# A change to a kernel

A Trainium2 kernel in raw Bass. Each change is traced through the code before it is run; then its result is given, and at the end why.

## The inputs

The reference program's inputs, by name, type and shape:

~~~text
x: float32 [32, 56, 256]
ctx_2048: float32 [32, 1500, 256]
mask_BxS2_ik0: int32 [32, 1500]
g_xattn: float32 [1]
g_ffn: float32 [1]
L0_xattn_Wq: float32 [256, 256]
L0_xattn_bq: float32 [256]
L0_xattn_Wk: float32 [256, 256]
L0_xattn_bk: float32 [256]
L0_xattn_Wv: float32 [256, 256]
L0_xattn_bv: float32 [256]
L0_xattn_Wo: float32 [256, 256]
L0_xattn_bo: float32 [256]
L0_xattn_ln_gamma: float32 [256]
L0_xattn_ln_beta: float32 [256]
L0_xattn_residual_scale: float32 []
L0_ffn_w_router: float32 [256, 8]
L0_ffn_w_fc: float32 [8, 256, 256]
L0_ffn_w_proj: float32 [8, 256, 256]
~~~

## The kernel

This version passes the check below. Parts that the changes do not touch are left out, as marked.

~~~python
import concourse.bass as bass
from concourse import mybir
from contextlib import ExitStack
B, S, D, T = 32, 56, 256, 1500
NH, HD = 16, 16
P = 128
KD = D // P
TC = 125
GC = 4
TG = TC * GC
NG = T // TG
NC = NG * GC
TOK = B * S
NT = TOK // P
NP = B // 2
PW = 2 * S
PG = 2 * NG
PC = 2 * NC
RT = 12
ST = 4
HS = NH // ST
HW = HS * HD
NE = 8
FT = 256
NF = TOK // FT
VW = HD + 1
PB = 6
# ... lines 28 to 34 stand in the diff
BIG = 3.0e38
# ... lines 36 to 42 stand in the diff
    AX = mybir.AxisListType
    with ExitStack() as ctx:
        def sem(name):
            return ctx.enter_context(nc.semaphore(name))
        def sb(name, shape, dt=fp32, scope=ctx):
            return scope.enter_context(nc.sbuf_tensor(name, shape, dt))
        def plain(ap):
            return ap.bitcast(fp32)
        def wait(eng, s, value):
            if not isinstance(value, int) or value > 0:
                eng.wait_ge(s, value)
        def step(f, e):
            return f * NE + e if isinstance(f, int) else None
        yT_hi = sb("yT_hi", [P, KD, TOK], fp32r)
        yT_lo = sb("yT_lo", [P, KD, TOK], fp32r)
        we_hi = sb("we_hi", [P, NW, KD, D], fp32r)
        we_lo = sb("we_lo", [P, NW, KD, D], fp32r)
        w_raw = sb("w_raw", [P, KD, D])
        wo = sb("wo", [P, KD, D])
# ... lines 62 to 68 stand in the diff
        tg = sb("tg", [P, 2])
        rs = sb("rs", [P, 1])
        held = [sb(f"held_{i}", [P, 1]) for i in range(3)]
        xq = sb("xq", [P, D])
        xn = sb("xn", [P, D])
        xr = sb("xr", [P, D])
# ... lines 75 to 84 stand in the diff
        var_e = [sb(f"var_e_{i}", [P, 1]) for i in range(3)]
        rstd = [sb(f"rstd_{i}", [P, 1]) for i in range(3)]
        att = ExitStack()
        wk_hi = sb("wk_hi", [P, KD, D], fp32r, scope=att)
# ... lines 89 to 129 left out
        ffn.close()
        sc_ps = ctx.enter_context(nc.psum_tensor("sc_ps", [P, 4, 512], fp32))
# ... lines 132 to 140 stand in the diff
        mask_in = sem("mask_in")
        wk_in = sem("wk_in")
# ... lines 143 to 161 left out
        k_lo = sem("k_lo")
        v_evac = sem("v_evac")
        q_step = sem("q_step")
        q_ready = sem("q_ready")
        scores_done = sem("scores_done")
        exp_done = sem("exp_done")
# ... lines 168 to 175 stand in the diff
        xT_done = sem("xT_done")
        qp_done = sem("qp_done")
# ... lines 178 to 185 stand in the diff
        op_done = sem("op_done")
        dlt_evac = sem("dlt_evac")
# ... lines 188 to 191 left out
        yt_done = sem("yt_done")
        yhi_done = sem("yhi_done")
        ylo_done = sem("ylo_done")
# ... lines 195 to 203 left out
        acc_in = [sem(f"acc_in{i}") for i in range(3)]
# ... lines 205 to 217 left out
        def _(sp):
            sp.dma_start(raw[:, 0, :, :], a["ctxT"][0]).then_inc(raw_in[0], 16)
            sp.dma_start(cst[:, :], a["cst"]).then_inc(cst_in, 16)
            sp.dma_start(wv[:, :, :], a["wv"]).then_inc(wv_in, 16)
            sp.dma_start(mask_i[0:TC, :], a["mask"]).then_inc(mask_in, 16)
            sp.dma_start(raw[:, 1, :, :], a["ctxT"][1]).then_inc(raw_in[1], 16)
            sp.dma_start(wr[:, :, :], a["wr"]).then_inc(wr_split, 16)
            sp.dma_start(wo[:, :, :], a["wo"]).then_inc(wo_in, 16)
# ... lines 226 to 252 stand in the diff
                sp.dma_start(out[:, 2 * f:2 * f + 2, :], acc[:, 2 * f:2 * f + 2, :]).then_inc(out_done, 16)
            sp.wait_ge(out_done, 16 * NF)
        @block.gpsimd
        def _(pool):
# ... lines 257 to 259 left out
            def inv_std(ln, i):
                pool.wait_ge(var_done[ln], i + 1)
                pool.tensor_tensor(rstd[ln][0:PW, :], var_e[ln][0:PW, :], mhalf[0:PW, :], ALU.pow)\
                    .then_inc(rstd_done[ln], 1)
            def x_plus_beta(i):
                pool.wait_ge(xr_in, 16 * i + 16)
                pool.tensor_tensor(xr[0:PW, :], xr[0:PW, :], bet[0:PW, :], ALU.add).then_inc(xb_done, 1)
            def expert_lo(i):
# ... lines 268 to 277 stand in the diff
                    inv_std(2, i - 1)
# ... lines 279 to 287 stand in the diff
                    at = step(f, e)
# ... lines 289 to 301 stand in the diff
            def mm3(ps, w_h, w_l, m_h, m_l, first, last):
                pe.matmul(ps, w_h, m_h, start=first, stop=False)
                pe.matmul(ps, w_h, m_l, start=False, stop=False)
                return pe.matmul(ps, w_l, m_h, start=False, stop=last)
            def k_proj(n, m, s, side=None):
# ... lines 307 to 312 left out
                for k in range(KD):
                    last = mm3(k_ps[:, m, 0:TG], wk_hi[:, k, ws], wk_lo[:, k, ws], c_hi[:, s, k, :], c_lo[:, s, k, :],
                               k == 0, k == KD - 1)
                last.then_inc(kproj_done, 1)
            def v_proj(n, half, s):
# ... lines 318 to 320 left out
                for j in range(2):
                    cs = slice((2 * half + j) * TC, (2 * half + j + 1) * TC)
                    for k in range(KD):
                        last = mm3(v_bank[0:TC, j * D:(j + 1) * D], c_hi[:, s, k, cs], c_lo[:, s, k, cs],
                                   wv_hi[:, k, :], wv_lo[:, k, :], k == 0, k == KD - 1)
                last.then_inc(vproj_done, 1)
# ... lines 327 to 337 stand in the diff
                else:
                    pe.wait_ge(kpart_done, 2 * (n - 1) + half + 1)
                    pe.wait_ge(vpart_done, 2 * (n - 1) + half + 1)
                k_rows = slice(part * HW, (part + 1) * HW)
# ... lines 342 to 362 left out
            def scores(i, c):
# ... lines 364 to 371 left out
                for m in range(KD):
                    for term, (k, q) in enumerate(((kh, q_hi), (kh, q_lo), (kl, q_hi))):
                        for r in range(2):
                            rows = slice(r * HW, (r + 1) * HW)
                            last = pe.matmul(sc_ps[0:TC, 2 * (c % 2) + r, m * HS * S:(m + 1) * HS * S],
                                             k[rows, g % 2, m, cs], q[rows, b, m, :, :], start=term == 0, stop=term == 2)
                last.then_inc(scores_done, 1)
            def pv(i, c):
# ... lines 380 to 385 left out
                for h in range(NH):
                    col, q = divmod(h, ST)
                    at = (h // HS % 2 * KD + h // (2 * HS)) * HS + h % HS
                    last = pe.matmul(o_ps[q * 32:q * 32 + VW, col * S:(col + 1) * S], vst[0:TC, c // GC % 2, c % GC, h, :],
# ... lines 390 to 420 stand in the diff
                both = logit_ps[part][:, t * 2 * NE:(t + 1) * 2 * NE]
                pe.matmul(both, yT_hi[:, 0, ts], wr_2[:, 0, :, :], start=True, stop=False, skip_group_check=True)
                for k in range(KD):
# ... lines 424 to 435 stand in the diff
                    more = not (final and q == PG - 1)
                    if first and q == 1:
                        pe.wait_ge(o_clear, 1)
# ... lines 439 to 446 stand in the diff
                    if first and q == 0:
                        pe.wait_ge(v_evac, 2)
                    scores(i, c + 1)
                    if not more:
                        pe.wait_ge(ylo_done, NP - 1)
                        pe.wait_ge(wr_split, 18)
                        pe.wait_ge(k_lo, KD * B * NG)
                        for t in range(RT):
# ... lines 455 to 475 stand in the diff
            x_transpose(0, first_side)
            pe.wait_ge(wq_in, 16)
            q_proj(0, first_side)
            pe.wait_ge(wlo_done, 1)
            k_proj(0, 0, 0)
            k_proj(0, 1, 0)
# ... lines 482 to 493 stand in the diff
                for m in range(KD):
                    ws = slice(m * P, (m + 1) * P)
                    for k in range(KD):
                        last = mm3(sc_ps[:, e % 2, m * FT:(m + 1) * FT], we_hi[:, 2 * e, k, ws], we_lo[:, 2 * e, k, ws],
                                   yT_hi[:, k, bass.ds(f * FT, FT)], yT_lo[:, k, bass.ds(f * FT, FT)], k == 0, k == KD - 1)
                last.then_inc(fc_done, 1)
            def proj(f, e):
# ... lines 501 to 503 left out
                for t in range(2):
                    ts = slice(t * P, (t + 1) * P)
                    for k in range(KD):
                        last = mm3(sc_ps[:, 2 + e % 2, t * D:(t + 1) * D], h_hi[:, e % NB, k, ts], h_lo[:, e % NB, k, ts],
                                   we_hi[:, 2 * e + 1, k, :], we_lo[:, 2 * e + 1, k, :], k == 0, k == KD - 1)
                last.then_inc(y2_done, 1)
            def experts(f, first=False):
                for e in range(NE):
# ... lines 512 to 529 stand in the diff
            pe.wait_ge(welo_done, NW)
            pe.wait_ge(exp_done, B * NC - 1)
            fc(0, 0)
            for d in range(GC, 0, -1):
# ... lines 534 to 540 stand in the diff
        @block.scalar
        def _(act):
# ... lines 543 to 547 left out
            def ctx_high(n, s, count):
# ... lines 549 to 551 left out
                act.activation(c_hi[:, s, :, :], raw[:, s, :, :], ACT.Copy).then_inc(ctx_hi, 1)
            def exps(i, c):
                n = i * PC + c
                act.wait_ge(scores_done, n + 1)
                wait(act, pv_done, n - PB + 1)
# ... lines 557 to 575 stand in the diff
                act.dma_start(w_raw[:, :, :], a["we"][bass.ds(i, 1)].squeeze(0)).then_inc(wraw_in, 16)
            def expert_hi(i):
                act.wait_ge(wraw_in, 16 * i + 16)
                act.activation(we_hi[:, bass.ds(i, 1), :, :].squeeze(1), w_raw[:, :, :], ACT.Copy).then_inc(wehi_done, 1)
            def load_xq(i):
                wait(act, xn_done, i)
                act.dma_start(xq[0:PW, :], a["x"][bass.ds(i * PW, PW), :]).then_inc(xq_in, 16)
            def load_xr(i):
                wait(act, x1_done, i)
                act.dma_start(xr[0:PW, :], a["x"][bass.ds(i * PW, PW), :]).then_inc(xr_in, 16)
            def store_x1(i):
                act.wait_ge(x1_done, i + 1)
                act.dma_start(x1_dram[bass.ds(i * PW, PW), :], x1[0:PW, :]).then_inc(x1_out, 16)
            def second_of_two(part):
# ... lines 590 to 600 stand in the diff
                        load_xr(i)
                        if not final:
# ... lines 603 to 615 stand in the diff
                        k_hi_evac(i * PG + q + 1, half, (q + 1) % 2)
                    if half == 0:
                        exps(i, 2 * u + 1)
                    if u == 1:
                        expert_hi(i)
                    if u == 11 and final:
                        second_of_two(0)
# ... lines 623 to 636 left out
            for m in range(KD):
# ... lines 638 to 646 stand in the diff
                    at = step(f, e)
                    act.wait_ge(fc_done, u + 1)
                    if not (first and e < 2):
                        act.wait_ge(sq_done, u - 1)
                    act.activation(h_relu[:, e % 2, :, :], sc_ps[:, e % 2, :].rearrange("p (m n) -> p m n", m=KD),
                                   ACT.Relu).then_inc(relu_done, 1)
                    act.wait_ge(sq_done, u + 1)
# ... lines 654 to 670 stand in the diff
        def _(dve):
# ... lines 672 to 676 left out
            def statistics(ln, i, src):
                dve.bn_stats(st6[ln][0:PW, :], src[0:PW, :]).then_inc(ln_step[ln], 1)
                dve.wait_ge(ln_step[ln], 2 * i + 1)
                dve.memset(held[ln][:, :], 0.0)
                dve.bn_aggr(mv[ln][0:PW, :], st6[ln][0:PW, :]).then_inc(ln_step[ln], 1)
                dve.wait_ge(ln_step[ln], 2 * i + 2)
# ... lines 683 to 688 stand in the diff
                dve.wait_ge(k_hi, KD * n + m + 1)
                dve.scalar_tensor_tensor(kl[:, s, m, :], k_ps[:, m, 0:TG], bk[:, m:m + 1], plain(kh[:, s, m, :]),
                                         ALU.add, ALU.subtract).then_inc(k_lo, 1)
# ... lines 692 to 695 left out
            def v_evac_step(n, half, s):
                v_bank = first_v[half] if isinstance(n, int) and n == 0 else v_ps
                dve.wait_ge(vproj_done, 2 * n + half + 1)
                wait(dve, pv_done, (n - 2) * GC + 2 * half + 2)
                shape = [TC, 2, NH, HD]
                dve.tensor_tensor(vst[0:TC, s, 2 * half:2 * half + 2, :, 0:HD],
# ... lines 702 to 709 stand in the diff
            def q_split(i, b):
                n = 2 * i + b
                src = qT[:, :, b * S:(b + 1) * S]
                dve.wait_ge(qT_done, i + 1)
                wait(dve, q_ready, 2 * n)
                dve.tensor_copy(q_rnd[:, :, :], src).then_inc(q_step, 1)
                dve.wait_ge(q_step, 2 * n + 1)
                dve.tensor_tensor(q_rem[:, :, :], src, plain(q_rnd[:, :, :]), ALU.subtract).then_inc(q_step, 1)
            def q_high(i, b):
                n = 2 * i + b
                dve.wait_ge(q_step, 2 * n + 2)
                wait(dve, scores_done, NC * (n - 1))
                q_diagonal(q_hi, b, plain(q_rnd[:, :, :]))
            def q_low(i, b):
                dve.wait_ge(q_step, 2 * (2 * i + b) + 2)
                q_diagonal(q_lo, b, q_rem[:, :, :])
            def q_diagonal(dst, b, part):
                shape = [P, KD, HS, S]
                dve.tensor_tensor(dst[:, b, :, :, :], part.unsqueeze(2).to_broadcast(shape),
                                  hmask[:, :].unsqueeze(1).unsqueeze(3).to_broadcast(shape), ALU.mult).then_inc(q_ready, 1)
            def o_evac_step(i, b):
                dve.wait_ge(pv_done, NC * (2 * i + b + 1))
                if b == 0:
# ... lines 733 to 755 stand in the diff
                statistics(1, i, dlt)
            def x_after(i):
                normalised(1, i, dlt, dlt).then_inc(x1_step, 1)
                dve.wait_ge(x1_step, 2 * i + 1)
                dve.tensor_tensor(dlt[0:PW, :], dlt[0:PW, :], gam[0:PW, :], ALU.mult).then_inc(x1_step, 1)
                dve.wait_ge(x1_step, 2 * i + 2)
                dve.wait_ge(xb_done, i + 1)
                wait(dve, x1_out, 16 * i)
                dve.tensor_tensor(x1[0:PW, :], dlt[0:PW, :], xr[0:PW, :], ALU.add).then_inc(x1_done, 1)
            def x_after_statistics(i):
                dve.wait_ge(x1_done, i + 1)
# ... lines 767 to 773 stand in the diff
                shape = [P, t1 - t0, NE]
                revs = rev_e[:, :].unsqueeze(1).to_broadcast(shape)
                return t0, t1, revs, (lambda b: b[:, t0:t1].unsqueeze(2).to_broadcast(shape))
            def route_largest(part, top, pick):
# ... lines 778 to 804 left out
            def clip(i, c):
# ... lines 806 to 873 stand in the diff
            dve.wait_ge(xq_in, 16)
            statistics(0, 0, xq)
            normalised(0, 0, xn, xq).then_inc(xn_done, 1)
# ... lines 877 to 883 left out
            q_split(0, 0)
            q_high(0, 0)
            q_low(0, 0)
            dve.wait_ge(mask_in, 16)
# ... lines 888 to 894 stand in the diff
                v_evac_step(0, half, 0)
            dve.memset(o_ps[:, :], 0.0).then_inc(o_clear, 1)
            dve.memset(held[0][:, :], 0.0).then_inc(ylo_done, 1)
# ... lines 898 to 906 left out
            dve.wait_ge(wr_split, 17)
# ... lines 908 to 916 stand in the diff
                for t in range(2):
# ... lines 918 to 923 left out
            def experts(f, first=False):
                for e in range(NE):
                    u = f * NE + e
                    dve.wait_ge(relu_done, u + 1)
                    if not (first and e < 2):
                        dve.wait_ge(hlo_done, u - 1)
                    r = h_relu[:, e % 2, :, :]
                    dve.tensor_tensor(h_sq[:, e % 2, :, :], r, r, ALU.mult).then_inc(sq_done, 1)
                    if e >= 2:
                        accumulate(f, e - 2)
                    elif not first:
                        accumulate(f - 1, NE - 2 + e)
                    beside_experts(step(f, e))
            def beside_experts(at):
# ... lines 938 to 972 stand in the diff
def kernel(x, ctx_2048, mask_BxS2_ik0, g_xattn, g_ffn, L0_xattn_Wq, L0_xattn_bq, L0_xattn_Wk, L0_xattn_bk,
           L0_xattn_Wv, L0_xattn_bv, L0_xattn_Wo, L0_xattn_bo, L0_xattn_ln_gamma, L0_xattn_ln_beta,
           L0_xattn_residual_scale, L0_ffn_w_router, L0_ffn_w_fc, L0_ffn_w_proj):
    import numpy as np
# ... lines 977 to 985 left out
    wo = np.ascontiguousarray(np.asarray(L0_xattn_Wo).T.reshape(KD, 2, ST, HD, D).transpose(2, 1, 3, 0, 4))
    r = np.arange(P)
    arrays = {
# ... lines 989 to 991 left out
        "wk": rows(np.asarray(L0_xattn_Wk).T), "wv": rows(np.asarray(L0_xattn_Wv).T), "wq": rows(np.asarray(L0_xattn_Wq).T),
        "wo": wo.reshape(P, KD, D), "wr": rows(L0_ffn_w_router),
        "we": np.ascontiguousarray(np.stack([rows(L0_ffn_w_fc), rows(L0_ffn_w_proj)], 1).reshape(NW, P, KD, D)),
        "rows": np.concatenate([row(v) for v in (L0_xattn_bv, L0_xattn_bo, L0_xattn_ln_gamma, L0_xattn_ln_beta,
# ... lines 996 to 1002 stand in the diff
    }
    nc = bacc.Bacc("TRN2", target_bir_lowering=False, num_devices=1)
    args = {k: nc.dram_tensor(f"in_{k}", v.shape, mybir.dt.from_np(v.dtype), kind="ExternalInput").ap()
# ... lines 1006 to 1012 stand in the diff
~~~

## The check

Each version is built for the chip and then run in the instruction-level simulator with its race detector on. The run must end, and the outputs must be finite and agree with the reference within bounds. A version can fail by a data race, a semaphore race, a deadlock, NaN or inf, wrong values, a read of memory that it has not written, or a refusal by the build. The simulator fills memory that was never written with NaN and refuses most reads of bytes that still belong to an earlier tile.

## Change 1, to the kernel above

~~~diff
--- before.py
+++ after.py
@@ -28,7 +28,7 @@
 UN = PC // 2
 NW = 2 * NE
 NB = 4
-CST = (P, P, NE, HS, KD, KD)
+CST = (P, NE, HS, KD, KD)
 EPS = 1e-5
 EXP_HI = 5.184705528587072e21
 EXP_LO = 1.9287498479639178e-22
@@ -36,7 +36,7 @@
 FAR = 1.0e30
 SCALE = HD ** -0.5
 RES_SCALE_MAX = 0.3
-def gated_cross_attention_moe(nc, a, x1_dram, out):
+def gated_cross_attention_moe(nc, a, x1_dram, sums_dram, inv_dram, out):
     fp32, fp32r, i32 = mybir.dt.float32, mybir.dt.float32r, mybir.dt.int32
     ALU = mybir.AluOpType
     ACT = mybir.ActivationFunctionType
@@ -62,7 +62,7 @@
         wr = sb("wr", [P, KD, NE])
         wr_2 = sb("wr_2", [P, KD, 2, NE], fp32r)
         cst = sb("cst", [P, sum(CST)])
-        ident, sumsel, rev_e, hmask, bk, bq = (cst[:, sum(CST[:i]):sum(CST[:i + 1])] for i in range(len(CST)))
+        ident, rev_e, hmask, bk, bq = (cst[:, sum(CST[:i]):sum(CST[:i + 1])] for i in range(len(CST)))
         rowv = sb("rowv", [P, 4 * D + 3])
         bv, bo, gam, bet = (rowv[:, i * D:(i + 1) * D] for i in range(4))
         gates = rowv[:, 4 * D:4 * D + 3]
@@ -75,10 +75,8 @@
         dlt = sb("dlt", [P, D])
         x1 = sb("x1", [P, D])
         ctxo = sb("ctxo", [P, ST, PW])
-        sum_hi = sb("sum_hi", [P, ST, PW], fp32r)
-        sum_lo = sb("sum_lo", [P, ST, PW], fp32r)
-        sumsel_r = sb("sumsel_r", [P, P], fp32r)
         rec = sb("rec", [P, ST, PW])
+        sums = sb("sums", [ST * ST * PW // HD, HD])
         mhalf = sb("mhalf", [P, 1])
         st6 = [sb(f"st6_{i}", [P, 6]) for i in range(3)]
         mv = [sb(f"mv_{i}", [P, 2]) for i in range(3)]
@@ -132,9 +130,9 @@
         k_ps = ctx.enter_context(nc.psum_tensor("k_ps", [P, KD, 512], fp32))
         v_ps = ctx.enter_context(nc.psum_tensor("v_ps", [P, 512], fp32))
         o_ps = ctx.enter_context(nc.psum_tensor("o_ps", [P, 512], fp32))
-        side_ps = k_ps[:, 0, :]
-        logit_ps = [k_ps[:, 1, :], o_ps[:, :]]
-        first_side = sc_ps[:, 0, :]
+        side_ps = [k_ps[:, 1, 0:KD * PW], k_ps[:, 1, KD * PW:512]]
+        logit_ps = [k_ps[:, 0, :], o_ps[:, :]]
+        first_side = sc_ps[:, 0, 0:KD * PW]
         first_v = [v_ps[:, :], sc_ps[:, 3, :]]
         cst_in = sem("cst_in")
         row_in = sem("row_in")
@@ -168,8 +166,6 @@
         clip_done = sem("clip_done")
         pv_done = sem("pv_done")
         o_evac = sem("o_evac")
-        sum_split = sem("sum_split")
-        sel_done = sem("sel_done")
         xq_in = sem("xq_in")
         xn_done = sem("xn_done")
         xt_done = sem("xt_done")
@@ -178,8 +174,10 @@
         qT_done = sem("qT_done")
         xr_in = sem("xr_in")
         xb_done = sem("xb_done")
-        sum_done = sem("sum_done")
-        sum_evac = sem("sum_evac")
+        sums_out = sem("sums_out")
+        sums_in = sem("sums_in")
+        inv_out = sem("inv_out")
+        inv_in = sem("inv_in")
         rec_done = sem("rec_done")
         norm_done = sem("norm_done")
         packed = sem("packed")
@@ -226,27 +224,45 @@
             def load_group(n, s):
                 wait(sp, ctx_split, KD * (n - 1))
                 sp.dma_start(raw[:, s, :, :], a["ctxT"][bass.ds(n, 1)].squeeze(0)).then_inc(raw_in[s], 16)
+            def gather_sums(i):
+                sp.wait_ge(o_evac, 2 * i + 2)
+                sp.dma_start(sums_dram, ctxo[HD:P:32, :, :].rearrange("q c n -> q (c n)")).then_inc(sums_out, 16)
+                sp.wait_ge(sums_out, 16 * (i + 1))
+                sp.dma_start(sums[:, :], sums_dram.rearrange("q (j k) -> (q j) k", k=HD)).then_inc(sums_in, 16)
+            def spread_inverses(i):
+                sp.wait_ge(rec_done, i + 1)
+                sp.dma_start(inv_dram.rearrange("q (j k) -> (q j) k", k=HD), sums[:, :]).then_inc(inv_out, 16)
+                sp.wait_ge(inv_out, 16 * (i + 1))
+                wait(sp, op_done, i)
+                for q in range(ST):
+                    sp.dma_start(rec[q * 32:(q + 1) * 32, :, :].rearrange("p c n -> p (c n)"),
+                                 inv_dram[q:q + 1, :].squeeze(0).partition_broadcast(32)).then_inc(inv_in, 16)
             def pack(i):
                 sp.wait_ge(norm_done, i + 1)
                 for q in range(ST):
                     sp.dma_start(rec[q * 32 + HD:q * 32 + 2 * HD, 0:ST:2, :],
                                  rec[q * 32:q * 32 + HD, 1:ST:2, :]).then_inc(packed, 16)
+            def pair(i):
+                for q in range(PG):
+                    if q == 4:
+                        gather_sums(i - 1)
+                    load_group(i * PG + q, q % 2)
+                    if q == 4:
+                        spread_inverses(i - 1)
+                pack(i - 1)
             for n in range(2, PG):
                 load_group(n, n % 2)
-            for q in range(PG):
-                load_group(PG + q, q % 2)
+            pair(1)
             with sp.Fori(2, NP) as i:
-                for q in range(PG):
-                    load_group(i * PG + q, q % 2)
-                    if q == 0:
-                        pack(i - 2)
-            pack(NP - 2)
+                pair(i)
             sp.wait_ge(pv_done, B * NC)
+            gather_sums(NP - 1)
             for part, (t0, t1, pairs) in enumerate(((0, 2, NP - 1), (2, RT, NP - 1), (RT, NT, NP))):
                 sp.wait_ge(x1_out, 16 * pairs)
                 sp.dma_start(acc[:, t0:t1, :], x1_dram[t0 * P:t1 * P, :].rearrange("(t p) d -> p t d", p=P))\
                     .then_inc(acc_in[part], 16)
-                if part == 0:
+                if part == 1:
+                    spread_inverses(NP - 1)
                     pack(NP - 1)
             for f in range(NF):
                 sp.wait_ge(acc_done, 2 * NE * (f + 1))
@@ -268,10 +284,12 @@
                 pool.wait_ge(wehi_done, i + 1)
                 pool.tensor_tensor(we_lo[:, bass.ds(i, 1), :, :].squeeze(1), w_raw[:, :, :],
                                    plain(we_hi[:, bass.ds(i, 1), :, :].squeeze(1)), ALU.subtract).then_inc(welo_done, 1)
-            def pair(i, first=False, final=False):
+            def pair(i, first=False, late=False):
                 expert_lo(i)
-                if not final:
+                if first:
                     inv_std(0, i + 1)
+                if not late:
+                    inv_std(0, i + 2)
                 if not first:
                     x_plus_beta(i - 1)
                     inv_std(1, i - 1)
@@ -279,9 +297,10 @@
             inv_std(0, 0)
             pool.wait_ge(scale_done, 4)
             pair(0, first=True)
-            with pool.Fori(1, NP - 1) as i:
+            with pool.Fori(1, NP - 2) as i:
                 pair(i)
-            pair(NP - 1, final=True)
+            pair(NP - 2, late=True)
+            pair(NP - 1, late=True)
             def h_low(f):
                 for e in range(NE):
                     u = f * NE + e
@@ -289,13 +308,14 @@
                     pool.wait_ge(hhi_done, u + 1)
                     pool.tensor_tensor(h_lo[:, e % NB, :, :], h_sq[:, e % 2, :, :], plain(h_hi[:, e % NB, :, :]),
                                        ALU.subtract).then_inc(hlo_done, 1)
-                    if at == 5:
+                    if at == 7:
                         x_plus_beta(NP - 1)
                         inv_std(1, NP - 1)
-                    if at == 6:
+                    if at == 8:
                         inv_std(2, NP - 1)
             h_low(0)
-            with pool.Fori(1, NF) as f:
+            h_low(1)
+            with pool.Fori(2, NF) as f:
                 h_low(f)
         @block.tensor
         def _(pe):
@@ -327,11 +347,11 @@
             def kv_terms(s, k):
                 return ((wk_hi, c_hi[:, s, k, :]), (wk_hi, c_lo[:, s, k, :]), (wk_lo, c_hi[:, s, k, :])), \
                        ((c_hi[:, s, k, :], wv_hi), (c_hi[:, s, k, :], wv_lo), (c_lo[:, s, k, :], wv_hi))
-            def kv_part(n, half, s, part, side=None):
+            def kv_part(n, half, s, part, freed=()):
                 if part == 0:
                     if half == 0:
                         pe.wait_ge(ctx_split, KD * (n + 1))
-                    if side:
+                    for side in freed:
                         wait(pe, *side)
                     wait(pe, k_lo, KD * (n - 1) + half + 1)
                     wait(pe, v_evac, 2 * n + half)
@@ -390,31 +410,27 @@
                                      prob[0:TC, c % PB, at * S:(at + 1) * S], start=(c % NC == 0 and col == 0),
                                      stop=(c % NC == NC - 1), skip_group_check=True)
                 last.then_inc(pv_done, 1)
-            def x_transpose(i, bank=side_ps):
+            def x_transpose(i, bank=side_ps[0]):
                 pe.wait_ge(xn_done, i + 1)
                 for k in range(KD):
                     last = pe.transpose(bank[:, k * PW:(k + 1) * PW], xn[0:PW, k * P:(k + 1) * P], ident[0:PW, 0:PW])
                 last.then_inc(xt_done, 1)
-            def q_proj(i, bank=side_ps):
+            def q_proj(i, bank=side_ps[0]):
                 pe.wait_ge(xT_done, i + 1)
                 for m in range(KD):
                     for k in range(KD):
                         last = pe.matmul(bank[:, m * PW:(m + 1) * PW], wq[:, k, m * P:(m + 1) * P], xnT[:, k, :],
                                          start=(k == 0), stop=(k == KD - 1))
                 last.then_inc(qp_done, 1)
-            def spread_sums(i):
-                pe.wait_ge(sum_split, 4 * i + 4)
-                pe.matmul(side_ps[:, 0:ST * PW], sumsel_r[:, :], sum_hi[:, :, :], start=True, stop=False)
-                pe.matmul(side_ps[:, 0:ST * PW], sumsel_r[:, :], sum_lo[:, :, :], start=False, stop=True).then_inc(sum_done, 1)
             def out_proj(i):
                 pe.wait_ge(packed, 16 * ST * (i + 1))
                 for k in range(KD):
-                    last = pe.matmul(side_ps[0:PW, 0:D], rec[:, 2 * k, :], wo[:, k, :], start=(k == 0), stop=(k == KD - 1))
+                    last = pe.matmul(side_ps[1][0:PW, 0:D], rec[:, 2 * k, :], wo[:, k, :], start=(k == 0), stop=(k == KD - 1))
                 last.then_inc(op_done, 1)
             def y_transpose(i):
                 pe.wait_ge(y_done, i + 1)
                 for k in range(KD):
-                    last = pe.transpose(side_ps[:, k * PW:(k + 1) * PW], dlt[0:PW, k * P:(k + 1) * P], ident[0:PW, 0:PW])
+                    last = pe.transpose(side_ps[1][:, k * PW:(k + 1) * PW], dlt[0:PW, k * P:(k + 1) * P], ident[0:PW, 0:PW])
                 last.then_inc(yt_done, 1)
             def router(part, t):
                 ts = slice(t * P, (t + 1) * P)
@@ -424,12 +440,18 @@
                     pe.matmul(both[:, 0:NE], yT_lo[:, k, ts], wr_2[:, k, 0, :], start=False, stop=False, skip_group_check=True)
                 pe.matmul(both, yT_hi[:, 1, ts], wr_2[:, 1, :, :], start=False, stop=True, skip_group_check=True)\
                     .then_inc(lg_done, 1)
-            def pair(i, first=False, final=False):
-                freed = {}
+            def pair(i):
+                first, late, final = i == 0, i >= NP - 2, i == NP - 1
+                freed = {3: [], 5: []}
                 if not first:
-                    freed.update({0: (ylo_done, i), 2: (sum_evac, i), 8: (dlt_evac, i)})
+                    freed[3].append((dlt_evac, i))
+                    freed[5].append((ylo_done, i + 1))
                 if not final:
-                    freed.update({4: (xT_done, i + 2), 6: (qT_done, i + 2)})
+                    freed[3].append((qT_done, i + 2))
+                if not late:
+                    freed[5].append((xT_done, i + 3))
+                if first:
+                    freed[1] = [(xT_done, 2)]
                 for q in range(PG):
                     n = i * PG + q + 1
                     c, slot = GC * q, (q + 1) % 2
@@ -439,8 +461,9 @@
                     if not (first and q == 0):
                         for d in range(GC, 0, -1):
                             pv(*((i, c - d) if q > 0 else (i - 1, PC - d)))
+                    beside_pv(i, q, first, late, final)
                     if more:
-                        kv_part(n, 0, slot, 0, freed.get(2 * q))
+                        kv_part(n, 0, slot, 0)
                     scores(i, c)
                     if more:
                         kv_part(n, 0, slot, 1)
@@ -455,21 +478,21 @@
                             router(0, t)
                     scores(i, c + 2)
                     if more:
-                        kv_part(n, 1, slot, 0)
-                        pe.wait_ge(k_lo, KD * n + 1)
-                    beside_scores(i, q, first, final)
+                        kv_part(n, 1, slot, 0, freed.get(q, ()))
                     scores(i, c + 3)
                     if more:
                         kv_part(n, 1, slot, 1)
-            def beside_scores(i, q, first, final):
-                if q == 0 and not first:
-                    spread_sums(i - 1)
-                if q == 1 and not final:
-                    x_transpose(i + 1)
-                if q == 2 and not final:
+            def beside_pv(i, q, first, late, final):
+                if q in (3, 5) or (first and q == 1):
+                    pe.wait_ge(k_lo, KD * (i * PG + q + 1))
+                if first and q == 1:
+                    x_transpose(1)
+                if q == 3 and not final:
                     q_proj(i + 1)
                 if q == 3 and not first:
                     out_proj(i - 1)
+                if q == 5 and not late:
+                    x_transpose(i + 2)
                 if q == 5 and not first:
                     y_transpose(i - 1)
             pe.wait_ge(cst_in, 16)
@@ -482,12 +505,10 @@
             pe.wait_ge(wlo_done, 2)
             for half in range(2):
                 v_proj(0, half, 0)
-            pair(0, first=True)
+            pair(0)
             pe.wait_ge(wo_in, 16)
-            pe.wait_ge(sel_done, 1)
-            for i in range(1, NP - 1):
+            for i in range(1, NP):
                 pair(i)
-            pair(NP - 1, final=True)
             def fc(f, e):
                 u = f * NE + e
                 wait(pe, relu_done, u - 1)
@@ -512,18 +533,16 @@
                     at = step(f, e)
                     if not (first and e == 0):
                         fc(f, e)
-                    if at == 1:
-                        pe.wait_ge(ylo_done, NP)
-                        spread_sums(NP - 1)
                     if e >= 2:
                         proj(f, e - 2)
                     elif not first:
                         proj(f - 1, NE - 2 + e)
-                    if at == 5:
+                    if at == 7:
+                        pe.wait_ge(ylo_done, NP)
                         out_proj(NP - 1)
-                    if at == 9:
+                    if at == 11:
                         y_transpose(NP - 1)
-                    if at == 12:
+                    if at == 14:
                         pe.wait_ge(ylo_done, NP + 1)
                         for t in range(RT, NT):
                             router(1, t)
@@ -534,7 +553,8 @@
                 pv(NP - 1, PC - d)
             experts(0, first=True)
             experts(1)
-            with pe.Fori(2, NF) as f:
+            experts(2)
+            with pe.Fori(3, NF) as f:
                 experts(f)
             proj(NF - 1, NE - 2)
             proj(NF - 1, NE - 1)
@@ -557,19 +577,15 @@
                 act.activation(prob[0:TC, c % PB, :].rearrange("p (c n) -> p c n", c=2),
                                sc_ps[0:TC, 2 * (c % 2):2 * (c % 2) + 2, 0:NH * S // 2], ACT.Exp,
                                scale=SCALE, bias=m_bias[0:TC, bass.ds(n, 1)]).then_inc(exp_done, 1)
-            def x_transposed(i, bank=side_ps):
+            def x_transposed(i, bank=side_ps[0]):
                 act.wait_ge(xt_done, i + 1)
+                wait(act, yt_done, i - 2)
                 wait(act, qp_done, i)
                 act.activation(xnT[:, :, :], bank[:, 0:KD * PW].rearrange("p (k n) -> p k n", k=KD),
                                ACT.Copy).then_inc(xT_done, 1)
-            def sums_spread(i):
-                act.wait_ge(sum_done, i + 1)
-                wait(act, op_done, i)
-                act.activation(rec[:, :, :], side_ps[:, 0:ST * PW].rearrange("p (c n) -> p c n", c=ST),
-                               ACT.Copy).then_inc(sum_evac, 1)
             def y_transposed(i):
                 act.wait_ge(yt_done, i + 1)
-                act.activation(yT_hi[:, :, bass.ds(i * PW, PW)], side_ps[:, 0:KD * PW].rearrange("p (k n) -> p k n", k=KD),
+                act.activation(yT_hi[:, :, bass.ds(i * PW, PW)], side_ps[1][:, 0:KD * PW].rearrange("p (k n) -> p k n", k=KD),
                                ACT.Copy).then_inc(yhi_done, 1)
             def load_matrix(i):
                 wait(act, welo_done, i)
@@ -590,11 +606,13 @@
                 cols = slice(0, RT) if part == 0 else slice(RT, NT)
                 act.wait_ge(diff_done, part + 1)
                 act.activation(e21[:, cols], e21[:, cols], ACT.Exp).then_inc(e21_done, 1)
-            def pair(i, first=False, final=False):
+            def pair(i, first=False, late=False, final=False):
                 for u in range(UN):
                     q, half = divmod(u, 2)
-                    if u == 0 and not final:
+                    if first and u == 0:
                         load_xq(i + 1)
+                    if u == 2 and not late:
+                        load_xq(i + 2)
                     if u == 10:
                         if not first:
                             store_x1(i - 1)
@@ -603,13 +621,13 @@
                             load_matrix(i + 1)
                     if half == 0 and not (final and q >= PG - 2):
                         ctx_high(i * PG + q + 2, q % 2, i * NG + q // 2 + 2)
+                    if first and u == 2:
+                        x_transposed(1)
+                    if u == 10 and not late:
+                        x_transposed(i + 2)
+                    if u == 10 and not first:
+                        y_transposed(i - 1)
                     exps(i, 2 * u)
-                    if u == 1 and not first:
-                        sums_spread(i - 1)
-                    if u == 3 and not final:
-                        x_transposed(i + 1)
-                    if u == 11 and not first:
-                        y_transposed(i - 1)
                     if half == 1:
                         exps(i, 2 * u + 1)
                     if not (final and q == PG - 1):
@@ -638,9 +656,10 @@
                 k_hi_evac(0, m, 0)
             act.wait_ge(m_ready, 1)
             pair(0, first=True)
-            with act.Fori(1, NP - 1) as i:
+            with act.Fori(1, NP - 2) as i:
                 pair(i)
-            pair(NP - 1, final=True)
+            pair(NP - 2, late=True)
+            pair(NP - 1, late=True, final=True)
             def hidden(f, first=False):
                 for e in range(NE):
                     u = f * NE + e
@@ -654,17 +673,16 @@
                     if not (first and e < NB):
                         act.wait_ge(y2_done, u - NB + 1)
                     act.activation(h_hi[:, e % NB, :, :], h_sq[:, e % 2, :, :], ACT.Copy).then_inc(hhi_done, 1)
-                    if at == 0:
-                        sums_spread(NP - 1)
-                    if at == 7:
+                    if at == 9:
                         store_x1(NP - 1)
-                    if at == 9:
+                    if at == 11:
                         y_transposed(NP - 1)
-                    if at == 15:
+                    if at == 17:
                         second_of_two(1)
             hidden(0, first=True)
             hidden(1)
-            with act.Fori(2, NF) as f:
+            hidden(2)
+            with act.Fori(3, NF) as f:
                 hidden(f)
             act.wait_ge(x1_out, 16 * NP)
         @block.vector
@@ -683,6 +701,8 @@
                 dve.tensor_scalar(var_e[ln][0:PW, :], mv[ln][0:PW, 1:2], EPS, None, ALU.add).then_inc(var_done[ln], 1)
             def normalised(ln, i, dst, src):
                 dve.wait_ge(rstd_done[ln], i + 1)
+                if ln == 0:
+                    wait(dve, xt_done, i)
                 return dve.tensor_scalar(dst[0:PW, :], src[0:PW, :], mv[ln][0:PW, 0:1], rstd[ln][0:PW, :],
                                          ALU.subtract, ALU.mult)
             def k_lo_evac(n, m, s):
@@ -702,8 +722,9 @@
                                   v_bank[0:TC, :].rearrange("p (j h d) -> p j h d", j=2, h=NH),
                                   bv[0:TC, :].rearrange("p (h d) -> p h d", h=NH).unsqueeze(1).to_broadcast(shape),
                                   ALU.add).then_inc(v_evac, 1)
-            def q_evac(i, bank=side_ps):
+            def q_evac(i, bank=side_ps[0]):
                 dve.wait_ge(qp_done, i + 1)
+                wait(dve, op_done, i - 1)
                 wait(dve, q_step, 4 * i)
                 dve.tensor_tensor(qT[:, :, :], bank[:, 0:KD * PW].rearrange("p (m n) -> p m n", m=KD),
                                   bq[:, :].unsqueeze(2).to_broadcast([P, KD, PW]), ALU.add).then_inc(qT_done, 1)
@@ -733,23 +754,15 @@
                     wait(dve, norm_done, i)
                 dve.tensor_copy(ctxo[:, :, b * S:(b + 1) * S],
                                 o_ps[:, 0:ST * S].rearrange("p (c n) -> p c n", c=ST)).then_inc(o_evac, 1)
-            def sums_split(i, b):
-                n, cols = 2 * i + b, slice(b * S, (b + 1) * S)
-                dve.wait_ge(o_evac, n + 1)
-                wait(dve, sum_done, i)
-                dve.tensor_copy(sum_hi[:, :, cols], ctxo[:, :, cols]).then_inc(sum_split, 1)
-                dve.wait_ge(sum_split, 2 * n + 1)
-                dve.tensor_tensor(sum_lo[:, :, cols], ctxo[:, :, cols], plain(sum_hi[:, :, cols]),
-                                  ALU.subtract).then_inc(sum_split, 1)
-            def inverse(i, col):
-                dve.wait_ge(sum_evac, i + 1)
-                dve.reciprocal(rec[:, col, :], rec[:, col, :]).then_inc(rec_done, 1)
+            def inverse(i):
+                dve.wait_ge(sums_in, 16 * (i + 1))
+                dve.reciprocal(sums[:, :], sums[:, :]).then_inc(rec_done, 1)
             def divide(i):
-                dve.wait_ge(rec_done, ST * (i + 1))
+                dve.wait_ge(inv_in, 16 * ST * (i + 1))
                 dve.tensor_tensor(rec[:, :, :], ctxo[:, :, :], rec[:, :, :], ALU.mult).then_inc(norm_done, 1)
             def delta(i):
                 dve.wait_ge(op_done, i + 1)
-                dve.scalar_tensor_tensor(dlt[0:PW, :], side_ps[0:PW, 0:D], rs[0:PW, 0:1], bo[0:PW, :],
+                dve.scalar_tensor_tensor(dlt[0:PW, :], side_ps[1][0:PW, 0:D], rs[0:PW, 0:1], bo[0:PW, :],
                                          ALU.mult, ALU.add).then_inc(dlt_evac, 1)
             def delta_statistics(i):
                 dve.wait_ge(dlt_evac, i + 1)
@@ -767,7 +780,7 @@
                 statistics(2, i, x1)
             def y_low(i):
                 dve.wait_ge(yhi_done, i + 1)
-                dve.tensor_tensor(yT_lo[:, :, bass.ds(i * PW, PW)], side_ps[:, 0:KD * PW].rearrange("p (k n) -> p k n", k=KD),
+                dve.tensor_tensor(yT_lo[:, :, bass.ds(i * PW, PW)], side_ps[1][:, 0:KD * PW].rearrange("p (k n) -> p k n", k=KD),
                                   plain(yT_hi[:, :, bass.ds(i * PW, PW)]), ALU.subtract).then_inc(ylo_done, 1)
             def route_parts(part):
                 t0, t1 = (0, RT) if part == 0 else (RT, NT)
@@ -806,68 +819,75 @@
                 dve.wait_ge(exp_done, i * PC + c + 1)
                 p = prob[0:TC, c % PB, :]
                 dve.tensor_scalar(p, p, EXP_LO, EXP_HI, ALU.max, ALU.min).then_inc(clip_done, 1)
-            def pair(i, first=False, final=False):
+            def pair(i, first=False, late=False, final=False):
                 for u in range(UN):
                     q, half = divmod(u, 2)
-                    before_clips(i, u, first, final)
+                    more = not (final and q == PG - 1)
+                    before_clips(i, u, first, late, final)
                     if not (final and q >= PG - 2):
                         ctx_low(i * PG + q + 2, half, q % 2)
-                    clip(i, 2 * u)
-                    if u == 11 and not first:
+                    if u == 10 and not first:
                         y_low(i - 1)
-                    if half == 1:
+                    if half == 0:
+                        if more:
+                            v_evac_step(i * PG + q + 1, half, (q + 1) % 2)
+                        clip(i, 2 * u)
+                        if more:
+                            k_lo_evac(i * PG + q + 1, half, (q + 1) % 2)
                         clip(i, 2 * u + 1)
-                    if not (final and q == PG - 1):
-                        v_evac_step(i * PG + q + 1, half, (q + 1) % 2)
-                        k_lo_evac(i * PG + q + 1, half, (q + 1) % 2)
-                    if half == 0:
+                    else:
+                        clip(i, 2 * u)
                         clip(i, 2 * u + 1)
-            def before_clips(i, u, first, final):
+                        if more:
+                            v_evac_step(i * PG + q + 1, half, (q + 1) % 2)
+                            k_lo_evac(i * PG + q + 1, half, (q + 1) % 2)
+            def x_statistics(i):
+                dve.wait_ge(xq_in, 16 * (i + 1))
+                statistics(0, i, xq)
+            def before_clips(i, u, first, late, final):
                 if u == 0:
+                    if first:
+                        x_statistics(1)
+                    q_split(i, 1)
                     if not first:
                         o_evac_step(i - 1, 1)
-                        sums_split(i - 1, 1)
-                    q_split(i, 1)
                 if u == 1:
+                    if first:
+                        normalised(0, 1, xn, xq).then_inc(xn_done, 1)
                     q_high(i, 1)
                 if u == 2:
-                    if not final:
-                        dve.wait_ge(xq_in, 16 * (i + 2))
-                        statistics(0, i + 1, xq)
                     q_low(i, 1)
                     if not first:
-                        inverse(i - 1, 0)
-                if u == 3:
-                    if not final:
-                        normalised(0, i + 1, xn, xq).then_inc(xn_done, 1)
+                        inverse(i - 1)
+                if u == 4:
                     if not first:
-                        inverse(i - 1, 1)
-                if u == 4 and not first:
-                    inverse(i - 1, 2)
-                    inverse(i - 1, 3)
-                if u == 5 and not first:
-                    divide(i - 1)
-                if u == 5 and not final:
-                    q_evac(i + 1)
+                        divide(i - 1)
+                    if not late:
+                        x_statistics(i + 2)
+                if u == 5 and not late:
+                    normalised(0, i + 2, xn, xq).then_inc(xn_done, 1)
                 if u == 6:
                     o_evac_step(i, 0)
-                    sums_split(i, 0)
-                if u == 6 and not final:
-                    q_split(i + 1, 0)
-                if u == 7 and not first:
-                    delta(i - 1)
-                if u == 7 and not final:
-                    q_high(i + 1, 0)
-                if u == 8:
+                    if not final:
+                        q_evac(i + 1)
+                    if not first:
+                        delta(i - 1)
+                if u == 7:
                     if not first:
                         delta_statistics(i - 1)
                     if not final:
-                        q_low(i + 1, 0)
-                if u == 9 and not first:
+                        q_split(i + 1, 0)
+                if u == 8 and not first:
                     x_after(i - 1)
-                    x_after_statistics(i - 1)
+                if u == 9:
+                    if not first:
+                        x_after_statistics(i - 1)
+                    if not final:
+                        q_high(i + 1, 0)
                 if u == 10 and not first:
                     normalised(2, i - 1, dlt, x1).then_inc(y_done, 1)
+                if u == 11 and not final:
+                    q_low(i + 1, 0)
                 if final and u == 11:
                     route_largest(0, top1, pick1)
                     route_largest(0, top2, pick2)
@@ -888,7 +908,6 @@
             dve.tensor_scalar(m_bias[0:TC, :], mask_i[0:TC, :], 0.5, -FAR, ALU.is_le, ALU.mult).then_inc(m_ready, 1)
             dve.wait_ge(row_in, 16)
             dve.wait_ge(ones_done, 2)
-            dve.tensor_copy(sumsel_r[:, :], sumsel[:, :]).then_inc(sel_done, 1)
             for m in range(KD):
                 k_lo_evac(0, m, 0)
             for half in range(2):
@@ -908,9 +927,10 @@
             dve.tensor_tensor(wr_2[:, :, 1, :], wr[:, :, :], plain(wr_2[:, :, 0, :]), ALU.subtract).then_inc(wr_split, 1)
             dve.wait_ge(scale_done, 4)
             pair(0, first=True)
-            with dve.Fori(1, NP - 1) as i:
+            with dve.Fori(1, NP - 2) as i:
                 pair(i)
-            pair(NP - 1, final=True)
+            pair(NP - 2, late=True)
+            pair(NP - 1, late=True, final=True)
             def accumulate(f, e):
                 u = f * NE + e
                 dve.wait_ge(y2_done, u + 1)
@@ -938,35 +958,34 @@
                 if at == 0:
                     route_weights(0)
                     o_evac_step(NP - 1, 1)
-                    sums_split(NP - 1, 1)
-                    inverse(NP - 1, 0)
-                    inverse(NP - 1, 1)
                 if at == 1:
-                    inverse(NP - 1, 2)
-                    inverse(NP - 1, 3)
+                    dve.wait_ge(acc_in[0], 16)
+                if at == 2:
+                    inverse(NP - 1)
+                if at == 4:
                     divide(NP - 1)
-                    dve.wait_ge(acc_in[0], 16)
-                if at == 5:
+                if at == 7:
                     delta(NP - 1)
                     delta_statistics(NP - 1)
-                if at == 6:
+                    dve.wait_ge(acc_in[1], 16)
+                if at == 8:
                     x_after(NP - 1)
                     x_after_statistics(NP - 1)
-                if at == 7:
+                if at == 9:
                     normalised(2, NP - 1, dlt, x1).then_inc(y_done, 1)
-                    dve.wait_ge(acc_in[1], 16)
-                if at == 10:
+                if at == 12:
                     y_low(NP - 1)
-                if at == 13:
+                if at == 15:
                     route_largest(1, top1, pick1)
-                if at == 14:
+                if at == 16:
                     route_largest(1, top2, pick2)
-                if at == 15:
+                if at == 17:
                     route_weights(1)
                     dve.wait_ge(acc_in[2], 16)
             experts(0, first=True)
             experts(1)
-            with dve.Fori(2, NF) as f:
+            experts(2)
+            with dve.Fori(3, NF) as f:
                 experts(f)
             accumulate(NF - 1, NE - 2)
             accumulate(NF - 1, NE - 1)
@@ -996,7 +1015,6 @@
                                                  g_xattn, g_ffn, L0_xattn_residual_scale)], 1),
         "cst": np.ascontiguousarray(np.concatenate([
             np.eye(P, dtype=np.float32),
-            (r[:, None] == r[None, :] // 32 * 32 + HD).astype(np.float32),
             np.tile(NE - np.arange(NE, dtype=np.float32), (P, 1)),
             (r[:, None] % HW // HD == np.arange(HS)[None, :]).astype(np.float32),
             np.asarray(L0_xattn_bk).reshape(KD, P).T, np.asarray(L0_xattn_bq).reshape(KD, P).T], 1)),
@@ -1006,7 +1024,9 @@
             for k, v in arrays.items()}
     out = nc.dram_tensor("out_y", (P, NT, D), mybir.dt.float32, kind="ExternalOutput").ap()
     x1_dram = nc.dram_tensor("x1_scratch", (TOK, D), mybir.dt.float32, kind="Internal").ap()
-    gated_cross_attention_moe(nc, args, x1_dram, out)
+    sums_dram = nc.dram_tensor("sums_scratch", (ST, ST * PW), mybir.dt.float32, kind="Internal").ap()
+    inv_dram = nc.dram_tensor("inv_scratch", (ST, ST * PW), mybir.dt.float32, kind="Internal").ap()
+    gated_cross_attention_moe(nc, args, x1_dram, sums_dram, inv_dram, out)
     got = run_bass_kernel_spmd(nc, [{f"in_{k}": v for k, v in arrays.items()}], core_ids=[0])
     y = got.results[0]["out_y"]
     return np.ascontiguousarray(y.transpose(1, 0, 2)).reshape(B, S, D)
~~~

### Trace

1. Hunks in order.
- `CST` loses one P entry; `sumsel` leaves `cst`. Two DRAM scratch APs, `sums_dram` and `inv_dram`, arrive.
- `sum_hi`, `sum_lo`, `sumsel_r` go; `sums` [112, 16] comes.
- `side_ps` becomes two parts of `k_ps` bank 1 (columns 0:224 and 224:512); `logit_ps[0]` moves to bank 0; `first_side` is narrowed.
- `sum_split`, `sel_done`, `sum_done`, `sum_evac` go; `sums_out`, `sums_in`, `inv_out`, `inv_in` come.
- SP: `gather_sums`, `spread_inverses`, `pair`, tail order. Pool: `inv_std(0, i+2)`, tail steps 7 and 8.
- PE: `freed` lists, `beside_pv` before the kv parts, x transposed two pairs ahead, expert steps 7/11/14.
- ACT: `load_xq(i+2)`, transposes at u=10. DVE: reciprocal on `sums`, new order in `pair`, expert steps. Host `cst` matches.

2. Constants. NG=3, NC=12, PG=6, PC=24, UN=12, NP=16, PW=112. `cst` unpacks five names from widths P, NE, HS, KD, KD, and the host concatenates eye, rev, hmask, bk, bq in that order. Memory shrinks: `sums` costs 64 bytes, and three large buffers go.

3. Data of the sums. `ctxo[HD:P:32, :, :]` is partitions 16, 48, 80, 112, the rows the old selector took. 4 x 448 = 1792 values go to `sums_dram`, then to 112 x 16 with j=28. The inverse DMA uses the same view, so `inv_dram[q]` holds the 448 inverses of row q, broadcast to partitions 32q..32q+31. All 128 rows of `rec` are written before `divide`. DMA takes its partition from dim 0, where the step of 32 sits. The two DRAM tensors are written before being read, under `sums_out` and `inv_out`.

4. Can the scratch or `sums` be overwritten early? `gather_sums(i)` follows `spread_inverses(i-1)` on SP, which waited `rec_done` i; that came after DVE's `sums_in` wait, so the `sums_dram` read had landed. `sums` was read by the DMA counted in `inv_out`, waited. `spread_inverses(i)` writes `inv_dram` after `rec_done` i+1, which DVE issues after `divide(i-1)` waited `inv_in` 64*i. `rec` waits `op_done` i, and out_proj(i-1) had waited `packed`. `ctxo` for b=0 is rewritten only after `norm_done` i, and `divide` follows `sums_in`. These all hold. `inv_in` is waited only at full multiples of 64.

5. Does SP block the group loads? Pair i, q=4: `gather_sums(i-1)` needs `o_evac` 2i, DVE u=0. The load of group 6i+4 needs `ctx_split` 2(6i+3), met by `ctx_low` at u=1. `spread_inverses` needs the reciprocal at u=2, which needs only the gather already issued. Group 6i+5 needs u=3; `pack(i-1)` needs `divide` at u=4. The next loads serve u=8 and later. No cycle.

6. Bank 1 at q=3. PE waits `k_lo` KD*(6i+4), both halves of group 6i+3, then writes q_proj(i+1) to side 0 and out_proj(i-1) to side 1. Could DVE read side 0 while PE writes side 1? That would be a bank collision by the Trainium skill's PSUM page, whatever the columns. `q_evac(i+1)` has `wait(dve, op_done, i)`, exactly the count out_proj(i-1) leaves. Both readers are DVE. The second-half kv part then waits `dlt_evac` i and `qT_done` i+2. Closed.

7. Bank 1 at q=5. x_transpose(i+2), then y_transpose(i-1). ACT's `x_transposed(i+2)` waits `yt_done` i, so PE has finished both. `y_transposed` follows on ACT, and DVE's `y_low` waits `yhi_done` i, so the reads do not overlap. `freed[5]` wants `ylo_done` i+1 (one from the memset plus i) and `xT_done` i+3. In the meantime PE writes bank 0, `v_ps` and `sc_ps` only. The accumulating groups run one after another in the bank, so each start flag clears no open group.

8. First pair. DVE u=0 takes x_statistics(1), fed by `load_xq(1)` at ACT u=0. DVE u=1 waits `rstd_done[0]` 2, and Pool first needs expert_lo(0), hence `expert_hi(0)` at the end of ACT u=1. Does ACT u=1 need DVE u=1? k_hi_evac(1,1) needs kproj from PE, whose kv_part(1,1) needs `v_evac` 3 and `k_lo` 2; v_evac_step(1,0) is in DVE u=0. The exps of chunks 0..3 have pv waits at or below zero. No cycle. PE q=1 then waits clips 0..3, `k_lo` 4, and `xn_done` 2; ACT u=2 evacuates and `freed[1]` waits `xT_done` 2.

9. x pipeline, i=7. `load_xq(9)` waits `xn_done` 9, set in pair 6 u=5. Statistics(0,9) at u=4 come after normalised(0,8), so `mv[0]` and `rstd[0]` are free. normalised(0,9) waits `xt_done` 9, the transpose of x 8 in pair 6. `x_transposed(9)` waits `qp_done` 9, q_proj(8) at q=3 of this pair. Pool supplies 1 and 2 in pair 0, then i+2 to 15 at i=13; late pairs supply none.

10. q path. q_split(i+1,0) at u=7 wants `q_ready` 4i+4, reached by q_low(i,1) at u=2. q_high at u=9 wants `scores_done` 12(2i+1). q_low at u=11 precedes the next pair's scores. q_evac wants `q_step` 4(i+1), set at u=0. Holds.

11. u=10 circularity. PE q=5 needs clips 16..19 (u=8, 9) and `k_lo` through u=9; y_transpose needs `y_done` from before_clips(10). DVE's `ctx_low` needs `ctx_high`, which ACT issues before `x_transposed`. `store_x1(i-1)` and `load_xr(i)` need `x1_done` i from u=8. Then `y_low`. It advances. The new v_evac before clip(2u) needs kv_part(n,0,1), which PE reaches without that clip; PE's second half needs `v_evac` 2n+1.

12. Last pair. At q=5 there is no kv part; y_transpose(14) uses bank 1 while routers write bank 0 after `k_lo` 192. `ylo_done` 15 covers pairs 0..13, 1568 tokens against 1536. `freed` is not needed again until expert step 7, which waits `ylo_done` 16.

13. Expert tail. o_evac at 0 lets SP gather; acc parts 0 and 1 need `x1_out` 240, already stored in pair 15. Reciprocal at 2, divide at 4, PE out_proj at 7 after proj(0,5), delta at 7. Pool x_plus_beta and inv_std at 7, x_after at 8, inv_std(2) at 8, normalised at 9, store at 9, transpose and evacuation at 11, y_low at 12, router at 14, largest at 15 and 16, second at ACT 17, weights at 17. acc tiles 2, 3 are first used at step 10, after the wait at 7; tiles 12 on belong to f=6. Steps 16 and 17 lie in f=2, now traced with an int on DVE, ACT and PE; Pool needs only up to 8. No cycle.

14. Legality. `sums` reciprocal is SBUF to SBUF. out_proj's 256 columns fit the 288 of side 1. Slice HD:P:32 does not divide evenly (112/32); four partitions result from normal slicing. `squeeze(0).partition_broadcast(32)` rests on a builder method whose code is left out.

15. No fault was found. The riskiest access is DVE's read of bank 1 in `q_evac` beside PE's out_proj write, closed by `wait(dve, op_done, i - 1)`, with `wait(act, yt_done, i - 2)` as its partner. The forecast is a pass, with some doubt over lines left out and the DMA views.

Verdict before the run: it passes the check (chance of passing: 83 in 100).

### Result

The version passed the check. It also gave the right result on a Trainium2 chip.

## Why change 1 passed

A near version failed with a data race:

~~~text
PsumBankConflict: PSUM bank conflict (core 0): DVE READ(k_ps) and the earlier PE WRITE(k_ps) both use PSUM bank 5, partitions 0-31, and nothing orders them: the earlier instruction is PE instruction #1712 and engine DVE is only synchronized with PE instructions through #1710.
Prior Instruction I-2290 :  PE Matmult out=[dt.float32@k_ps_set+736:[[1024, 112], [1, 256]]] in=[dt.float32@wo_set+256:[[512, 128], [1, 256]], dt.float32@rec_set+224:[[448, 128], [1, 112]]] start_tensor_calc=False stop_tensor_calc=True tile_size=(128, 128) tile_position=(0, 0)  update:S[op_done]++1
[cut]
~~~

From that version to this one:

~~~diff
--- before.py
+++ after.py
@@ -258,10 +258,10 @@
             sp.wait_ge(pv_done, B * NC)
             gather_sums(NP - 1)
-            spread_inverses(NP - 1)
             for part, (t0, t1, pairs) in enumerate(((0, 2, NP - 1), (2, RT, NP - 1), (RT, NT, NP))):
                 sp.wait_ge(x1_out, 16 * pairs)
                 sp.dma_start(acc[:, t0:t1, :], x1_dram[t0 * P:t1 * P, :].rearrange("(t p) d -> p t d", p=P))\
                     .then_inc(acc_in[part], 16)
-                if part == 0:
+                if part == 1:
+                    spread_inverses(NP - 1)
                     pack(NP - 1)
             for f in range(NF):
@@ -580,4 +580,5 @@
             def x_transposed(i, bank=side_ps[0]):
                 act.wait_ge(xt_done, i + 1)
+                wait(act, yt_done, i - 2)
                 wait(act, qp_done, i)
                 act.activation(xnT[:, :, :], bank[:, 0:KD * PW].rearrange("p (k n) -> p k n", k=KD),
@@ -724,4 +725,5 @@
             def q_evac(i, bank=side_ps[0]):
                 dve.wait_ge(qp_done, i + 1)
+                wait(dve, op_done, i - 1)
                 wait(dve, q_step, 4 * i)
                 dve.tensor_tensor(qT[:, :, :], bank[:, 0:KD * PW].rearrange("p (m n) -> p m n", m=KD),
~~~

The tightest place is `k_ps` bank 1, which now holds both halves of `side_ps`. At `q == 3` PE issues `q_proj(i + 1)` into columns 0:224, then, once `packed` allows it, `out_proj(i - 1)` into 256 of the columns 224:512. `wait_ge(qp_done, i + 1)` in `q_evac` covers only the first of these. The added `wait(dve, op_done, i - 1)`, called with i+1, asks for i, the count that `out_proj(i - 1)` leaves.

The near version lacks that line. Its message names a PE Matmult at `k_ps_set+736` = 512 + 224, 256 columns wide, updating `op_done`: the last matmul of `out_proj`. DVE was synchronized only through #1710. `out_proj` has two matmuls, so #1710 is likely the last of `q_proj`, and the unnamed DVE read is likely `q_evac`.

The deciding rule is in the message and in the Trainium skill's PSUM page: two engines may not use one bank and quadrant at once, even at disjoint columns.

The twin hazard is ACT reading the bank in `x_transposed(i + 2)` while `y_transpose(i - 1)` writes it. `wait(act, yt_done, i - 2)` asks for i and closes it. The near version lacks this wait too, but its message reports only the DVE case, so the ACT case is not shown by a run of its own. The third difference, the later `spread_inverses(NP - 1)` on SP, has nothing to do with the bank. By the printed code it breaks a cycle of waits in the near version: DVE waits for `acc_in[0]` at step 1, before the `inverse(NP - 1)` of step 2 that `spread_inverses(NP - 1)` waits for. The message does not report that either.

The trace in hindsight. The forecast was right. Step 6 decided it: it asked about the very collision in the message and closed it with `wait(dve, op_done, i)`, and the count i recounts correctly. Step 7 closed the ACT twin with `yt_done` i. Step 14 rested on left-out builder code for `squeeze(0).partition_broadcast(32)` and on the strided slice of `ctxo`; the pass, in the simulator and on the chip, settles both for these shapes. It also settles the doubt over left-out lines that step 15 kept open, as far as this check reaches.

To carry over. When two small matmul results are packed into different columns of one PSUM bank and quadrant, check for each evacuation on ACT or DVE that it waits for the other PE write into that bank too, not only for the write of its own columns, or that PE holds that other write until the evacuation is done.
